# Rescheduling of the value projection and of the FFN weight transposes within the first round, with new PSUM banks for the W_proj transposes

A Trainium2 kernel in raw Bass, reviewed for correctness before it was run.

## The reference

~~~python
import numpy as np
import jax
import jax.numpy as jnp
def _softmax(x, axis=-1):
    return jax.nn.softmax(x, axis=axis)
def _gelu(x):
    return jax.nn.gelu(x, approximate=True)
def _silu(x):
    return jax.nn.silu(x)
def _sigmoid(x):
    return jax.nn.sigmoid(x)
def _layernorm(x, axis=-1, eps=1e-05):
    m = jnp.mean(x, axis=axis, keepdims=True)
    v = jnp.var(x, axis=axis, keepdims=True)
    return (x - m) / jnp.sqrt(v + eps)
def _scatter_add(tgt, idx, src, axis=0):
    return tgt.at[idx].add(src)
def _segment_sum(src, seg, n):
    return jax.ops.segment_sum(src, seg, n)
kernel_name = 'mk_flamingo_gated_d1_seqx_r4_434a43'
def setup_inputs(seed: int=0):
    np.random.seed(seed)
    _w = jnp.asarray
    def _rec_inputs():
        import jax
        import jax.numpy as jnp
        _rk = jax.random.key(seed)
        x = 7.22e-05 + 1 * jax.random.normal(jax.random.fold_in(_rk, 1), (2, 1024, 256), jnp.float32)
        _lenS = 1024 - jax.random.randint(jax.random.fold_in(_rk, 7), (2,), 0, max(1, 1024 // 4) + 1, jnp.int32)
        _lenS2 = 64 - jax.random.randint(jax.random.fold_in(_rk, 8), (2,), 0, max(1, 64 // 4) + 1, jnp.int32)
        _ctx_1024P = jax.random.normal(jax.random.fold_in(_rk, 11), (2, 16, 256), jnp.float32)
        _ctx_1024c = jax.random.dirichlet(jax.random.fold_in(_rk, 511), 0.3 * jnp.ones((16,), jnp.float32), (2, 64))
        _ctx_1024t = jnp.einsum('bsk,bkd->bsd', _ctx_1024c, _ctx_1024P)
        _ctx_1024t = _ctx_1024t * jax.lax.rsqrt(jnp.mean(jnp.square(_ctx_1024t)) + 1e-12) * 0.953939
        ctx_1024 = 4.13588e-05 + 0.999923 * (_ctx_1024t + 0.3 * jax.random.normal(jax.random.fold_in(_rk, 611), (2, 64, 256), jnp.float32))
        _validS = jnp.arange(1024)[None, :] < _lenS[:, None]
        _validS2 = jnp.arange(64)[None, :] < _lenS2[:, None]
        _causal = jnp.tril(jnp.ones((1024, 1024), dtype=bool))
        mask_1x1xSxS2_fk1 = jnp.where(jnp.broadcast_to(_validS2[0:1, None, None, :], (1, 1, 1024, 64)), 1.0, 0.0).astype(jnp.float32)
        _g = jax.random.normal(jax.random.fold_in(_rk, 9001), (2, 1), jnp.float32)
        _g = jnp.sign(_g) * jnp.maximum(jnp.abs(_g), 1.0) + (_g == 0) * 1.0
        g_xattn = _g[0]
        g_ffn = _g[1]
        return (x, ctx_1024, mask_1x1xSxS2_fk1, g_xattn, g_ffn)
    x, ctx_1024, mask_1x1xSxS2_fk1, g_xattn, g_ffn = _rec_inputs()
    def _L0_xattn_setup():
        import jax, jax.numpy as jnp
        import numpy as np
        D_MODEL = 256
        NUM_HEADS = 16
        DEPTH = D_MODEL // NUM_HEADS
        B, S = (4, 512)
        NEG = -1000000000.0
        def _split_heads(x):
            b, s, _ = x.shape
            return x.reshape(b, s, NUM_HEADS, DEPTH).transpose(0, 2, 1, 3)
        key = jax.random.key(seed)
        ks = jax.random.split(key, 12)
        q = jax.random.normal(ks[0], (B, S, D_MODEL), dtype=jnp.float32)
        k = jax.random.normal(ks[1], (B, S, D_MODEL), dtype=jnp.float32)
        v = jax.random.normal(ks[2], (B, S, D_MODEL), dtype=jnp.float32)
        mask = (1.0 - jnp.tril(jnp.ones((S, S), dtype=jnp.float32)))[None, None]
        scale = 1.0 / np.sqrt(D_MODEL)
        Wq = jax.random.normal(ks[3], (D_MODEL, D_MODEL), dtype=jnp.float32) * scale
        Wk = jax.random.normal(ks[4], (D_MODEL, D_MODEL), dtype=jnp.float32) * scale
        Wv = jax.random.normal(ks[5], (D_MODEL, D_MODEL), dtype=jnp.float32) * scale
        Wo = jax.random.normal(ks[6], (D_MODEL, D_MODEL), dtype=jnp.float32) * scale
        bq = jnp.zeros((D_MODEL,), jnp.float32)
        bk = jnp.zeros((D_MODEL,), jnp.float32)
        bv = jnp.zeros((D_MODEL,), jnp.float32)
        bo = jnp.zeros((D_MODEL,), jnp.float32)
        return {'query': q, 'key': k, 'value': v, 'mask': mask, 'Wq': Wq, 'bq': bq, 'Wk': Wk, 'bk': bk, 'Wv': Wv, 'bv': bv, 'Wo': Wo, 'bo': bo}
    _L0_xattn_all = _L0_xattn_setup()
    _L0_xattn_in = {k: v for k, v in _L0_xattn_all.items() if k in ('Wq', 'bq', 'Wk', 'bk', 'Wv', 'bv', 'Wo', 'bo')}
    del _L0_xattn_all
    def _L0_ffn_setup():
        import jax, jax.numpy as jnp
        import numpy as np
        BITS = 8
        LORA_RANK = 16
        LORA_ALPHA = 32
        SCALING = LORA_ALPHA / LORA_RANK
        def fake_quant_weight(w, bits=BITS):
            qmax = 2.0 ** (bits - 1) - 1
            scale = jnp.max(jnp.abs(w)) / qmax
            wq = jnp.clip(jnp.round(w / scale), -qmax - 1, qmax) * scale
            return w + jax.lax.stop_gradient(wq - w)
        def qat_lora_linear(x, W, b, A, B):
            Wq = fake_quant_weight(W)
            base = jnp.einsum('bsi,oi->bso', x, Wq) + b
            lora = jnp.einsum('bsr,or->bso', jnp.einsum('bsi,ri->bsr', x, A), B)
            return base + SCALING * lora
        key = jax.random.key(seed)
        ks = jax.random.split(key, 9)
        d, f = (256, 1024)
        s_in = 1.0 / np.sqrt(d)
        s_ff = 1.0 / np.sqrt(f)
        return {'hidden_states': jax.random.normal(ks[0], (4, 512, d), jnp.float32), 'W_fc': jax.random.normal(ks[1], (f, d), jnp.float32) * s_in, 'b_fc': jnp.zeros((f,), jnp.float32), 'A_fc': jax.random.normal(ks[2], (LORA_RANK, d), jnp.float32) * s_in, 'B_fc': jnp.zeros((f, LORA_RANK), jnp.float32), 'W_proj': jax.random.normal(ks[3], (d, f), jnp.float32) * s_ff, 'b_proj': jnp.zeros((d,), jnp.float32), 'A_proj': jax.random.normal(ks[4], (LORA_RANK, f), jnp.float32) * s_ff, 'B_proj': jnp.zeros((d, LORA_RANK), jnp.float32)}
    _L0_ffn_all = _L0_ffn_setup()
    _L0_ffn_in = {k: v for k, v in _L0_ffn_all.items() if k in ('W_fc', 'b_fc', 'A_fc', 'B_fc', 'W_proj', 'b_proj', 'A_proj', 'B_proj')}
    del _L0_ffn_all
    return {'x': x, 'ctx_1024': ctx_1024, 'mask_1x1xSxS2_fk1': mask_1x1xSxS2_fk1, 'g_xattn': g_xattn, 'g_ffn': g_ffn, 'L0_xattn_Wq': _L0_xattn_in['Wq'], 'L0_xattn_bq': _L0_xattn_in['bq'], 'L0_xattn_Wk': _L0_xattn_in['Wk'], 'L0_xattn_bk': _L0_xattn_in['bk'], 'L0_xattn_Wv': _L0_xattn_in['Wv'], 'L0_xattn_bv': _L0_xattn_in['bv'], 'L0_xattn_Wo': _L0_xattn_in['Wo'], 'L0_xattn_bo': _L0_xattn_in['bo'], 'L0_ffn_W_fc': _L0_ffn_in['W_fc'], 'L0_ffn_b_fc': _L0_ffn_in['b_fc'], 'L0_ffn_A_fc': _L0_ffn_in['A_fc'], 'L0_ffn_B_fc': _L0_ffn_in['B_fc'], 'L0_ffn_W_proj': _L0_ffn_in['W_proj'], 'L0_ffn_b_proj': _L0_ffn_in['b_proj'], 'L0_ffn_A_proj': _L0_ffn_in['A_proj'], 'L0_ffn_B_proj': _L0_ffn_in['B_proj']}
def reference(x, ctx_1024, mask_1x1xSxS2_fk1, g_xattn, g_ffn, L0_xattn_Wq, L0_xattn_bq, L0_xattn_Wk, L0_xattn_bk, L0_xattn_Wv, L0_xattn_bv, L0_xattn_Wo, L0_xattn_bo, L0_ffn_W_fc, L0_ffn_b_fc, L0_ffn_A_fc, L0_ffn_B_fc, L0_ffn_W_proj, L0_ffn_b_proj, L0_ffn_A_proj, L0_ffn_B_proj):
    import jax
    import jax.numpy as jnp
    def _L0_xattn_ref(query, key, value, mask, Wq, bq, Wk, bk, Wv, bv, Wo, bo):
        import jax, jax.numpy as jnp
        import numpy as np
        D_MODEL = 256
        NUM_HEADS = 16
        DEPTH = D_MODEL // NUM_HEADS
        B, S = (4, 512)
        NEG = -1000000000.0
        def _split_heads(x):
            b, s, _ = x.shape
            return x.reshape(b, s, NUM_HEADS, DEPTH).transpose(0, 2, 1, 3)
        q = _split_heads(query @ Wq + bq)
        k = _split_heads(key @ Wk + bk)
        v = _split_heads(value @ Wv + bv)
        scores = jnp.einsum('bhqd,bhkd->bhqk', q, k) / jnp.sqrt(jnp.asarray(DEPTH, q.dtype))
        scores = scores + mask * NEG
        weights = jax.nn.softmax(scores, axis=-1)
        out = jnp.einsum('bhqk,bhkd->bhqd', weights, v)
        out = out.transpose(0, 2, 1, 3).reshape(query.shape[0], -1, D_MODEL)
        return out @ Wo + bo
    def _L0_ffn_ref(hidden_states, W_fc, b_fc, A_fc, B_fc, W_proj, b_proj, A_proj, B_proj):
        import jax, jax.numpy as jnp
        import numpy as np
        BITS = 8
        LORA_RANK = 16
        LORA_ALPHA = 32
        SCALING = LORA_ALPHA / LORA_RANK
        def fake_quant_weight(w, bits=BITS):
            qmax = 2.0 ** (bits - 1) - 1
            scale = jnp.max(jnp.abs(w)) / qmax
            wq = jnp.clip(jnp.round(w / scale), -qmax - 1, qmax) * scale
            return w + jax.lax.stop_gradient(wq - w)
        def qat_lora_linear(x, W, b, A, B):
            Wq = fake_quant_weight(W)
            base = jnp.einsum('bsi,oi->bso', x, Wq) + b
            lora = jnp.einsum('bsr,or->bso', jnp.einsum('bsi,ri->bsr', x, A), B)
            return base + SCALING * lora
        h = qat_lora_linear(hidden_states, W_fc, b_fc, A_fc, B_fc)
        h = jax.nn.gelu(h, approximate=False)
        h = qat_lora_linear(h, W_proj, b_proj, A_proj, B_proj)
        return h
    x = x + jnp.tanh(g_xattn[0]) * _L0_xattn_ref(_layernorm(x, axis=-1), ctx_1024, ctx_1024, mask_1x1xSxS2_fk1, L0_xattn_Wq, L0_xattn_bq, L0_xattn_Wk, L0_xattn_bk, L0_xattn_Wv, L0_xattn_bv, L0_xattn_Wo, L0_xattn_bo)
    x = x + jnp.tanh(g_ffn[0]) * _L0_ffn_ref(_layernorm(x, axis=-1), L0_ffn_W_fc, L0_ffn_b_fc, L0_ffn_A_fc, L0_ffn_B_fc, L0_ffn_W_proj, L0_ffn_b_proj, L0_ffn_A_proj, L0_ffn_B_proj)
    return x
_drawn_inputs = setup_inputs
def setup_inputs(seed=0):
    import zlib
    import numpy as np
    out = dict(_drawn_inputs(seed))
    spreads = {'L0_xattn_bq': (0.0, 0.339),
     'L0_xattn_bk': (0.0, 0.8),
     'L0_xattn_bv': (0.0, 0.1),
     'L0_xattn_bo': (0.0, 0.1),
     'L0_ffn_b_fc': (0.0, 0.1),
     'L0_ffn_B_fc': (0.0, 0.1),
     'L0_ffn_b_proj': (0.0, 0.1),
     'L0_ffn_B_proj': (0.0, 0.1)}
    factors = {}
    for name, (base, spread) in spreads.items():
        noise = np.random.default_rng([zlib.crc32(name.encode()), seed]).standard_normal(out[name].shape)
        drawn = base * np.exp(spread * noise) if base else spread * noise
        out[name] = jnp.asarray(drawn.astype(out[name].dtype))
    for name, factor in factors.items():
        out[name] = (out[name] * factor).astype(out[name].dtype)
    return out
~~~

## The kernel before

This version passed the check below.

Parts that the change does not touch are left out, as marked.

~~~python
from contextlib import ExitStack
import concourse.bass as bass
from concourse import mybir
F32 = mybir.dt.float32
F32R = mybir.dt.float32r
BF16 = mybir.dt.bfloat16
ALU = mybir.AluOpType
ACT = mybir.ActivationFunctionType
AX_X = mybir.AxisListType.X
ABSMAX = bass.bass_isa.ReduceOp.absmax
P = 128
NEG = -1000000000.0
EPS = 1e-5
QMAX = 127.0
ROUNDER = 1.5 * 2.0**23
LORA_SCALING = 2.0
HIDDEN_SLOTS = 4
SHIFT_SLOTS = 4
LAG = 3
HIDDEN_TAIL = 4
EARLY = 2
EXP_AND_LN = "natural_log_exp_and_others"
def before_loop():
    return ([("biasT", 0), ("ctxT", 1), ("kT", 2), ("v", 3)]
            + [(("xT", k), 4 + k) for k in range(2)] + [(("q", m), 6 + m) for m in range(2)])
def weight_products():
    names = ("wfcT0", "wfcT1", "bfcT0", "bfcT1", "aT", "bprojT")
    return [(name, 6 + n % 2) for n, name in enumerate(names)]
def round_products(first, last):
    order = []
    if not first:
        order.append(("t2", 3))
    for u in range(8):
        order.append((("scores", u), u % 2))
        if u >= LAG:
            order.append((("shiftT", u - LAG), 2 + (u - LAG) % 2))
    order += [(("o", 0), 4), (("den", 0), 5)]
    order += [(("shiftT", u), 2 + u % 2) for u in range(8 - LAG, 8)]
    order += [(("o", 1), 4), (("den", 1), 5)]
    order += weight_products() if first else [(("down", t), 6 + t % 2) for t in range(4)]
    if not last:
        order += [(("xT", k), k) for k in range(2)]
    order += [(("proj", t), (4, 5, 2, 3)[t]) for t in range(4)]
    if not last:
        order += [(("q", m), m) for m in range(2)]
    order += [(("x2T", k), 4 + k) for k in range(2)] + [("lora1", 2)]
    order += [(("up", f), (6, 7, 0, 1, 4, 5, 6, 7)[f]) for f in range(8)]
    if first:
        order += [(f"wprojT{n}", n) for n in range(2)]
    return order
def after_loop():
    return [("t2", 3)] + [(("down", t), (6, 7, 4, 5)[t]) for t in range(4)]
def flamingo_block(nc, x, ctx, mask, g_xattn, g_ffn, Wq, bq, Wk, bk, Wv, bv, Wo, bo,
                   W_fc, b_fc, A_fc, B_fc, W_proj, b_proj, A_proj, B_proj, out):
    NB, S, D = x.shape
    KC = ctx.shape[1]
    DH = 16
    H = D // DH
    F = W_fc.shape[0]
    R = A_fc.shape[0]
    KD = D // P
    HH = H // KD
    PAIRS = HH // 2
    HP = P // 2
    QUADS = H // 4
    FC = F // P
    T = 4
    N = T * P
    C = S // N
    CHUNKS = NB * C
    UNITS = KD * T
    SCORE_SCALE = float(DH) ** -0.5
    assert D == 256 and KC == 64 and C == 2 and NB * KC == P and F == 1024 and UNITS == 8 and 4 * DH == HP
    parts, bases, at = {}, {}, [0] * 8
    for name, order, times in (("before", before_loop(), 1), ("first", round_products(True, False), 1),
                               ("body", round_products(False, False), CHUNKS - 2),
                               ("last", round_products(False, True), 1), ("after", after_loop(), 1)):
        uses, place = [0] * 8, {}
        for key, bank in order:
            place[key] = (bank, uses[bank])
            uses[bank] += 1
        parts[name], bases[name] = place, (list(at), uses)
        at = [a + times * n for a, n in zip(at, uses)]
    def bank_of(part, key):
        return parts[part][key][0]
    def prior_uses(part, key, i=0):
        bank, use = parts[part][key]
        base, per_round = bases[part]
        if part == "body":
            return (i - 1) * per_round[bank] + (base[bank] + use)
        return base[bank] + use
    def nth(chunk, per_chunk, k=0):
        return chunk * per_chunk + (k + 1)
    with ExitStack() as stack:
        def sb(name, shape, dt=F32):
            return stack.enter_context(nc.sbuf_tensor(name, shape, dt))
        def sem(name):
            return stack.enter_context(nc.semaphore(name))
# ... lines 99 to 106 left out
        BIASES = KD + QUADS + FC
# ... lines 108 to 119 left out
        wfc_sb, wproj_sb = sb("wfc_sb", [P, FC, D]), sb("wproj_sb", [P, KD, F])
        wfcT = sb("wfcT", [P, KD, F], F32R)
        wprojT = sb("wprojT", [P, FC, D], F32R)
        wmax, wmax_all = sb("wmax", [P, 2]), sb("wmax_all", [P, 2])
        wscale, wscale_inv, lora_gain = sb("wscale", [P, 2]), sb("wscale_inv", [P, 2]), sb("lora_gain", [P, 2])
        ffn_gain = sb("ffn_gain", [P, 1])
        COPIES = 4
        LR = COPIES * R
        LOW = slice(LR // 2, LR)
# ... lines 129 to 158 left out
        ps = stack.enter_context(nc.psum_tensor("ps", [P, 8, 512], F32))
# ... lines 160 to 190 left out
        def bank(part, key):
            return ps[:, bank_of(part, key)]
        def freed(part, key):
            return bank_free[bank_of(part, key)]
        block = stack.enter_context(nc.Block())
# ... lines 196 to 230 left out
        def _(pool):
# ... lines 232 to 294 left out
            def take_round(part, i):
# ... lines 296 to 324 left out
                for f in range(FC):
                    key = ("up", f)
                    pool.wait_ge(hidden_ready, nth(i, FC, f))
                    pool.sem_inc(freed(part, key), 1)
                    nc.gpsimd.tensor_scalar(h_hi[:, f], hidden[:, f % HIDDEN_SLOTS], 1.0, 0.0,
                                            ALU.mult, ALU.add).then_inc(h_hi_ready, 1)
# ... lines 331 to 338 left out
        def _(act):
            for v, row in ((bq, 0), (b_fc, KD + QUADS)):
                rows = v.rearrange("(k p) -> k p", p=P)
                act.dma_start(bias_rows[row:row + rows.shape[0], :], rows).then_inc(bias_loaded, 16)
            for n in range(2):
                act.dma_start(bias_rows[KD:KD + QUADS, n * HP:(n + 1) * HP],
                              bk.rearrange("(g p) -> g p", p=HP)).then_inc(bias_loaded, 16)
            wait_full(act, "before", "ctxT")
            ctx_columns = bank("before", "ctxT")[:, 0:KD * P].rearrange("p (k b n) -> p k b n", k=KD, b=NB)
            nc.scalar.activation(ctxT[:], ctx_columns, ACT.Copy).then_inc(ctxT_ready, 1)
            wait_full(act, "before", "biasT")
            src = bank("before", "biasT")[:, 0:BIASES]
            nc.scalar.activation(bk_cols, src[:, KD:KD + QUADS], ACT.Copy, scale=SCORE_SCALE)
            nc.scalar.activation(bq_cols, src[:, 0:KD], ACT.Copy)
            nc.scalar.activation(bfc_cols, src[:, KD + QUADS:], ACT.Copy).then_inc(bias_ready, 1)
            act.wait_ge(bias_ready, 1)
            act.sem_inc(freed("before", "biasT"), 1)
            wait_full(act, "before", "kT")
            for g in range(QUADS):
                last = nc.scalar.activation(kT[:, g], bank("before", "kT")[:, g * P:(g + 1) * P]
# ... lines 359 to 361 left out
            def normed_transposed(part, i):
                for k in range(KD):
                    key = ("xT", k)
                    wait_full(act, part, key, i)
                    nc.scalar.activation(xnT[:, k], bank(part, key), ACT.Copy).then_inc(freed(part, key), 1)
            def queries_high(part, i):
                for g in range(QUADS):
                    m, row = g // 2, g % 2 * HP
                    key = ("q", m)
                    if g % 2 == 0:
                        wait_full(act, part, key, i)
                    nc.scalar.activation(qT[0:HP, g], bank(part, key)[row:row + HP], ACT.Identity,
                                         bias=bq_cols[row:row + HP, m:m + 1]).then_inc(qhi_ready, 1)
            normed_transposed("before", 0)
            for n in range(2):
                for k in range(KD):
                    last = nc.scalar.activation(ctxT_twice[:, k, :, n], ctx_columns[:, k], ACT.Copy)
            last.then_inc(ctxT_twice_ready, 1)
            act.wait_ge(ctxT_twice_ready, 1)
            act.sem_inc(freed("before", "ctxT"), 1)
            act.wait_ge(gates_loaded, 32)
            nc.scalar.activation(gates_tanh[:], gates[:], ACT.Tanh).then_inc(gates_ready, 1)
            queries_high("before", 0)
            def t2_high(part, i):
                wait_full(act, part, "t2", i)
                nc.scalar.activation(t2[:], bank(part, "t2")[0:LR], ACT.Copy).then_inc(t2hi_ready, 1)
            def take_round(part, i):
                def exponentials(u):
                    m, t = u // T, u % T
                    key = ("shiftT", u)
                    wait_full(act, part, key, i)
                    nc.scalar.activation(probsT[:, m, :, t * P:(t + 1) * P],
                                         bank(part, key).rearrange("p (j n) -> p j n", j=PAIRS), ACT.Exp)\
                        .then_inc(freed(part, key), 1)
                def guess_inverse(m):
                    key = ("den", m)
                    wait_full(act, part, key, i)
                    nc.scalar.activation(den_ln[:], bank(part, key), ACT.Ln).then_inc(den_ln_ready, 1)
                    act.wait_ge(den_ln_ready, nth(i, KD, m))
                    if m == 1:
                        act.wait_ge(oT_ready, nth(i, KD, 0))
                    nc.scalar.activation(den_guess, den_ln[:], ACT.Exp, scale=-1.0).then_inc(den_guessed, 1)
                def unround_weights(n):
                    act.wait_ge(weights_clipped, n + 1)
                    nc.scalar.activation((wfc_int, wproj_int)[n], (wfc_sb, wproj_sb)[n][:], ACT.Copy, bias=-ROUNDER)\
                        .then_inc(wint_ready, 1)
                act.preload_act_table_set(EXP_AND_LN)
                if part != "first":
                    t2_high(part, i)
                for u in range(UNITS - LAG):
                    exponentials(u)
                    if part == "first" and u == 0:
                        unround_weights(0)
                    if part == "first" and u == 2:
                        for n in range(2):
                            key = f"wfcT{n}"
                            wait_full(act, part, key)
                            nc.scalar.activation(wfcT[:, n], bank(part, key).bitcast(BF16), ACT.Copy)\
                                .then_inc(freed(part, key), 1)
                guess_inverse(0)
                for u in range(UNITS - LAG, UNITS):
                    exponentials(u)
                guess_inverse(1)
                if part == "first":
                    for n in range(2):
                        key = f"bfcT{n}"
                        wait_full(act, part, key)
                        nc.scalar.activation(bfcT[:, n * 512:(n + 1) * 512], bank(part, key)[0:LR], ACT.Copy)\
                            .then_inc(freed(part, key), 1)
                if part != "last":
                    normed_transposed(part, i)
                    queries_high(part, i)
                if part == "first":
                    key = "bprojT"
                    wait_full(act, part, key)
                    nc.scalar.activation(bprojT[:], bank(part, key)[0:LR].rearrange("p (n d) -> p n d", n=2),
                                         ACT.Copy).then_inc(freed(part, key), 1)
                for k in range(KD):
                    key = ("x2T", k)
                    wait_full(act, part, key, i)
                    nc.scalar.activation(x2T_hi[:, k], bank(part, key), ACT.Copy).then_inc(x2hi_ready, 1)
                act.preload_act_table(ACT.Gelu)
                wait_full(act, part, "lora1", i)
                nc.scalar.activation(t1[:], bank(part, "lora1")[0:LR], ACT.Copy).then_inc(t1hi_ready, 1)
                for f in range(FC):
                    key = ("up", f)
                    wait_full(act, part, key, i)
                    act.wait_ge(h_split, nth(i, FC, f))
                    nc.scalar.activation(hidden[:, f % HIDDEN_SLOTS], bank(part, key), ACT.Gelu,
                                         bias=bfc_cols[:, f:f + 1], scale=wscale[:, 0:1]).then_inc(hidden_ready, 1)
                    if part == "first":
                        if f == 0:
                            unround_weights(1)
                        if f in (6, 7):
                            n = f - 6
                            key = f"wprojT{n}"
                            wait_full(act, part, key)
                            nc.scalar.activation(wprojT[:, n * FC // 2:(n + 1) * FC // 2],
                                                 bank(part, key).bitcast(BF16).rearrange("p (f d) -> p f d", d=D),
                                                 ACT.Copy).then_inc(freed(part, key), 1)
            take_round("first", 0)
            with act.Fori(1, CHUNKS - 1) as i:
                take_round("body", i)
            take_round("last", CHUNKS - 1)
            t2_high("after", 0)
        @block.vector
        def _(dve):
            steps = [0]
            def step(instruction):
                steps[0] += 1
                instruction.then_inc(vector_step, 1)
                dve.wait_ge(vector_step, steps[0])
            def layernorm_stats(n, src, t):
                instruction = nc.vector.bn_stats(stats[:, n, t], src[:, t])
                if t == T - 1:
                    instruction.then_inc(stats_ready[n], 1)
            def layernorm_moments(n, j):
                dve.wait_ge(stats_ready[n], nth(j, 1))
                dve.sem_inc(stats_waited, 1)
                for t in range(T):
                    last = nc.vector.bn_aggr(moments[:, n, t], stats[:, n, t])
                last.then_inc(moments_ready[n], 1)
            def layernorm_apply(n, src, j):
                dve.wait_ge(moments_ready[n], nth(j, 1))
                dve.wait_ge(rstd_ready[n], nth(j, 1))
                for t in range(T):
                    nc.vector.tensor_scalar(normed[:, n, t], src[:, t], moments[:, n, t, 0:1], rstd[:, n, t:t + 1],
                                            ALU.subtract, ALU.mult).then_inc(normed_ready[n], 1)
            def queries_low(part, i, j, quads=range(QUADS)):
                for g in quads:
                    m, row = g // 2, g % 2 * HP
                    key = ("q", m)
                    dve.wait_ge(qhi_ready, nth(j, QUADS, g))
                    nc.vector.scalar_tensor_tensor(qT[HP:P, g], bank(part, key)[row:row + HP],
                                                   bq_cols[row:row + HP, m:m + 1], qT[0:HP, g].bitcast(F32),
                                                   ALU.add, ALU.subtract).then_inc(qT_ready, 1)
                    if g % 2:
                        dve.wait_ge(qT_ready, nth(j, QUADS, g))
                        dve.sem_inc(freed(part, key), 1)
            dve.sem_inc(h_split, HIDDEN_SLOTS)
            nc.vector.memset(v_blocks[:], 0.0)
            step(nc.vector.memset(pair_ones[:], 0.0))
# ... lines 504 to 513 left out
            nc.vector.tensor_tensor(kT_lo[:], kT[:], kT_hi[:].bitcast(F32), ALU.subtract).then_inc(kT_split, 1)
            dve.sem_inc(freed("before", "kT"), 1)
            dve.wait_ge(consts_ready, 1)
            def keys_high(e):
# ... lines 518 to 543 left out
            def read_a(part):
# ... lines 545 to 552 left out
                nc.vector.tensor_tensor(aprojT[:, :, :, 1], src_proj, aprojT[:, :, :, 0].bitcast(F32), ALU.subtract)\
                    .then_inc(freed(part, "aT"), 1)
            def clip_weights(n):
                flat = (wfc_sb, wproj_sb)[n][:].rearrange("p a d -> p (a d)")
# ... lines 557 to 559 left out
            def t2_low(part, j, i):
                dve.wait_ge(t2hi_ready, nth(j, 1))
                nc.vector.tensor_tensor(t2[LOW], bank(part, "t2")[LOW], t2[LOW].bitcast(F32), ALU.subtract)\
                    .then_inc(freed(part, "t2"), 1)
            def gated_ffn(part, j, t, i):
                key = ("down", t)
                dve.wait_ge(x2_b_ready, nth(j, 1))
                wait_full(dve, part, key, i)
                nc.vector.scalar_tensor_tensor(out_sb[:, t], bank(part, key)[:, 0:D], ffn_gain[:, 0:1],
                                               out_sb[:, t], ALU.mult, ALU.add).then_inc(freed(part, key), 1)
            def take_round(part, i):
                entry, chunk_of_entry = (i // C, i % C) if isinstance(i, int) else (dve.snap(i // C), dve.snap(i % C))
                def mask_scores(u):
# ... lines 573 to 577 left out
                    nc.vector.tensor_tensor(
                        shifted[:, slot], bank(part, key).rearrange("p (h k) -> p h k", h=HH),
                        mask_neg[:, chunk_of_entry * T + u % T].unsqueeze(1).broadcast_to([P, HH, KC]), ALU.add)\
                        .then_inc(freed(part, key), 1)
                def row_maxima(u):
                    slot = u % SHIFT_SLOTS
                    wait_read(dve, part, ("scores", u), i)
                    nc.vector.tensor_reduce(row_max[:, slot], shifted[:, slot], AX_X, ALU.max).then_inc(max_ready, 1)
                def normalise(m):
                    dve.wait_ge(den_guessed, nth(i, KD, m))
                    nc.vector.tensor_tensor(den_fix, bank(part, ("den", m)), den_guess, ALU.mult)\
                        .then_inc(freed(part, ("den", m)), 1)
                    wait_full(dve, part, ("o", m), i)
                    nc.vector.scalar_tensor_tensor(oT[:, m], bank(part, ("o", m)), -1.0, den_guess,
                                                   ALU.mult, ALU.mult).then_inc(freed(part, ("o", m)), 1)
                    wait_read(dve, part, ("den", m), i)
                    wait_read(dve, part, ("o", m), i)
                    nc.vector.scalar_tensor_tensor(oT[:, m], den_fix, 2.0, oT[:, m],
                                                   ALU.subtract, ALU.mult).then_inc(oT_ready, 1)
                def gated_attention():
                    dve.wait_ge(x_bo_ready, nth(i, 1))
                    for t in range(T):
                        key = ("proj", t)
                        wait_full(dve, part, key, i)
                        nc.vector.scalar_tensor_tensor(x2[:, t], bank(part, key)[:, 0:D], gates_tanh[:, 0:1],
                                                       x2[:, t], ALU.mult, ALU.add).then_inc(freed(part, key), 1)
                        if t:
                            wait_read(dve, part, ("proj", t - 1), i)
                            layernorm_stats(1, x2, t - 1)
                    wait_read(dve, part, ("proj", T - 1), i)
                    layernorm_stats(1, x2, T - 1)
                def split_normed_low():
                    for k in range(KD):
                        key = ("x2T", k)
                        dve.wait_ge(x2hi_ready, nth(i, KD, k))
                        nc.vector.tensor_tensor(x2T_lo[:, k], bank(part, key), x2T_hi[:, k].bitcast(F32),
                                                ALU.subtract).then_inc(freed(part, key), 1)
                def split_lora1():
                    key = "lora1"
                    dve.wait_ge(t1hi_ready, nth(i, 1))
                    nc.vector.tensor_tensor(t1[LOW], bank(part, key)[LOW], t1[LOW].bitcast(F32), ALU.subtract)\
                        .then_inc(freed(part, key), 1)
                def split_hidden_low():
                    for f in range(FC):
                        dve.wait_ge(h_hi_ready, nth(i, FC, f))
                        nc.vector.tensor_tensor(h_lo[:, f], hidden[:, f % HIDDEN_SLOTS],
                                                h_hi[:, f].bitcast(F32), ALU.subtract).then_inc(h_split, 1)
                mask_scores(0)
                for u in range(UNITS):
                    if u + 1 < UNITS:
                        mask_scores(u + 1)
                    row_maxima(u)
                    if part == "first" and u == 2:
                        wait_full(dve, "before", "v")
                        step(nc.vector.tensor_tensor(
                            v_twice[:], bank("before", "v").rearrange("p (b d) -> p b d", b=NB),
                            bv_sb[:].unsqueeze(1).broadcast_to([P, NB, D]), ALU.add))
                        dve.sem_inc(freed("before", "v"), 1)
                    if u == 2:
                        v_pairs = v_twice[:, entry, :].rearrange("p (j i d) -> p j i d", i=2, d=DH)
                        nc.vector.tensor_copy(v_blocks[0:KC, :, 0], v_pairs[0:KC, :, 0])
                        nc.vector.tensor_copy(v_blocks[KC:P, :, 1], v_pairs[KC:P, :, 1]).then_inc(v_blocks_ready, 1)
                    if part == "first":
                        if u == 0:
                            clip_weights(0)
                        if u == 1:
                            queries_low("before", 0, 0, (2, 3))
                    else:
                        if u == 1:
                            t2_low(part, i - 1, i)
                        if u == 5:
                            gated_ffn(part, i - 1, 0, i)
                normalise(0)
                if part != "last":
                    dve.wait_ge(x_loaded, 16 * i + 32)
                    for t in range(T):
                        layernorm_stats(0, x_sb, t)
                    layernorm_moments(0, i + 1)
                if part == "first":
                    largest_weights(1)
                if part != "first":
                    gated_ffn(part, i - 1, 1, i)
                if part != "last":
                    layernorm_apply(0, x_sb, i + 1)
                normalise(1)
                if part == "first":
                    weight_scale(1)
                    nc.vector.tensor_scalar(ffn_gain[:], wscale[:, 1:2], gates_tanh[:, 1:2], None, ALU.mult)
                    keys_high(1)
                else:
                    gated_ffn(part, i - 1, 2, i)
                if part == "body":
                    gated_ffn(part, i - 1, 3, i)
                gated_attention()
                layernorm_moments(1, i)
                if part == "first":
                    clip_weights(1)
                if part == "last":
                    gated_ffn(part, i - 1, 3, i)
                if part != "last":
                    queries_low(part, i, i + 1, (0,))
                layernorm_apply(1, x2, i)
                if part == "first":
                    read_a(part)
                if part != "last":
                    queries_low(part, i, i + 1, (1, 2, 3))
# ... lines 684 to 694 left out
        def _(pe):
# ... lines 696 to 756 left out
            def transpose_wfc(part):
                pe.wait_ge(wint_ready, 1)
                for k in range(KD):
                    dst = claim(part, f"wfcT{k}").bitcast(BF16)
                    for f in range(FC):
                        last = nc.tensor.transpose(dst[:, f * P:(f + 1) * P], wfc_int[:, f, k * P:(k + 1) * P],
                                                   ident_bf[:])
                    done(last, part, f"wfcT{k}")
            def transpose_bfc(part):
                pe.wait_ge(lora_prepared, 1)
# ... lines 767 to 773 left out
            def transpose_wproj(part):
                pe.wait_ge(wint_ready, 2)
                for n in range(2):
                    dst = claim(part, f"wprojT{n}").bitcast(BF16)
                    for c in range(FC // 2):
                        f = n * FC // 2 + c
                        for k in range(KD):
                            last = nc.tensor.transpose(dst[:, c * D + k * P:c * D + (k + 1) * P],
                                                       wproj_int[:, k, f * P:(f + 1) * P], ident_bf[:])
                    done(last, part, f"wprojT{n}")
            def transpose_a_and_bproj(part):
                pe.wait_ge(lora_prepared, 2)
# ... lines 786 to 798 left out
            def lora2(part, j, f):
                pe.wait_ge(h_split, nth(j, FC, f + HIDDEN_SLOTS))
                for n, h in enumerate((h_hi, h_lo)):
                    last = nc.tensor.matmul(bank(part, "t2")[0:LR], aprojT[:, f].rearrange("p c a r -> p (c a r)"),
                                            h[:, f], start=(f == 0 and n == 0), stop=(f == FC - 1 and n == 1))
                if f == FC - 1:
                    done(last, part, "t2")
            def down(part, t, i, blocks=range(FC)):
                dst = claim(part, ("down", t), i) if blocks[0] == 0 else bank(part, ("down", t))
                tile = slice(t * P, (t + 1) * P)
                for f in blocks:
                    for n, h in enumerate((h_hi, h_lo)):
                        nc.tensor.matmul(dst[:, 0:D], h[:, f, tile], wprojT[:, f],
                                         start=(f == 0 and n == 0), stop=False)
                if blocks[-1] < FC - 1:
                    return
# ... lines 815 to 818 left out
            def take_round(part, i):
# ... lines 820 to 847 left out
                    dst = claim(part, ("o", m), i)
                    for j in range(PAIRS):
                        last = nc.tensor.matmul(dst[32 * j:32 * j + 32],
                                                v_blocks[:, m * PAIRS + j].rearrange("p i d -> p (i d)"),
                                                probsT[:, m, j], start=True, stop=True)
                    done(last, part, ("o", m))
                def project():
                    pe.wait_ge(oT_ready, nth(i, KD, 1))
                    for t in range(T):
                        dst = claim(part, ("proj", t), i)
                        for m in range(KD):
                            last = nc.tensor.matmul(dst[:, 0:D], oT[:, m, t * P:(t + 1) * P], wo_sb[:, m],
                                                    start=(m == 0), stop=(m == KD - 1))
                        done(last, part, ("proj", t))
                def lora1():
                    if part == "first":
                        wait_read(pe, part, "aT")
                    dst = claim(part, "lora1", i)
                    for v in (x2T_hi, x2T_lo):
                        for k in range(KD):
                            if v is x2T_lo:
                                wait_read(pe, part, ("x2T", k), i)
                            for w in (afcT_hi, afcT_lo):
                                last = nc.tensor.matmul(dst[0:LR], w[:, k].rearrange("p a r -> p (a r)"), v[:, k],
                                                        start=(k == 0 and v is x2T_hi and w is afcT_hi),
                                                        stop=(k == KD - 1 and v is x2T_lo and w is afcT_lo))
                    done(last, part, "lora1")
                def up_high(f):
                    dst = claim(part, ("up", f), i)
                    for k in range(KD):
                        pe.wait_ge(x2hi_ready, nth(i, KD, k))
                        nc.tensor.matmul(dst, wfcT[:, k, f * P:(f + 1) * P], x2T_hi[:, k], start=(k == 0), stop=False)
                def up_low(f):
                    for k in range(KD):
                        nc.tensor.matmul(bank(part, ("up", f)), wfcT[:, k, f * P:(f + 1) * P], x2T_lo[:, k],
                                         start=False, stop=False)
                def up_lora(f):
                    wait_read(pe, part, "lora1", i)
                    done(nc.tensor.matmul(bank(part, ("up", f)), bfcT[:, f * P:(f + 1) * P], t1[:],
                                          start=False, stop=True), part, ("up", f))
                j = i - 1
                next_part = {"first": "body", "body": "body", "last": "after"}[part]
                for u in range(UNITS):
                    scores(u)
                    if u >= LAG:
                        transpose_shifted(u - LAG)
                    if part == "first":
                        if u == 1:
                            values()
                        if u == 5:
                            transpose_wfc(part)
                    else:
                        if u == 1:
                            for f in range(FC - HIDDEN_TAIL, FC):
                                lora2(part, j, f)
                        if u == 3:
                            down(part, 0, i)
                pe.wait_ge(v_blocks_ready, nth(i, 1))
                weighted_values(0)
                for u in range(UNITS - LAG, UNITS):
                    transpose_shifted(u)
                    if part != "first" and u >= UNITS - 2:
                        down(part, 1, i, (range(FC // 2), range(FC // 2, FC))[u - (UNITS - 2)])
                weighted_values(1)
                if part == "first":
                    transpose_bfc(part)
                    pe.wait_ge(wo_loaded, 16)
                else:
                    down(part, 2, i)
                    if part == "body":
                        down(part, 3, i)
                if part != "last":
                    transpose_normed(part, i, "xT", 0, i + 1)
                project()
                if part != "last":
                    queries(part, i)
                else:
                    down(part, 3, i)
                if part == "first":
                    transpose_a_and_bproj(part)
                    pe.wait_ge(k_hi_ready, NB)
                    pe.wait_ge(k_lo_ready, NB)
                transpose_normed(part, i, "x2T", 1, i)
                for f in range(EARLY):
                    up_high(f)
                lora1()
                for f in range(EARLY):
                    up_low(f)
                for f in range(EARLY, FC):
                    up_high(f)
                    up_low(f)
                    up_lora(f - EARLY)
                    if f == HIDDEN_TAIL:
                        claim(next_part, "t2", i + 1)
                    if f >= HIDDEN_TAIL:
                        lora2(next_part, i, f - HIDDEN_TAIL)
                    if part == "first" and f == 6:
                        transpose_wproj(part)
                for f in range(FC - EARLY, FC):
                    up_lora(f)
                if part == "first":
                    wait_read(pe, part, "wprojT1")
            take_round("first", 0)
            with pe.Fori(1, CHUNKS - 1) as i:
                take_round("body", i)
            take_round("last", CHUNKS - 1)
            j = CHUNKS - 1
            for f in range(FC - HIDDEN_TAIL, FC):
                lora2("after", j, f)
            for t in range(T):
                down("after", t, 0)
_INS = ["x", "ctx_1024", "mask_1x1xSxS2_fk1", "g_xattn", "g_ffn",
        "L0_xattn_Wq", "L0_xattn_bq", "L0_xattn_Wk", "L0_xattn_bk", "L0_xattn_Wv", "L0_xattn_bv",
        "L0_xattn_Wo", "L0_xattn_bo", "L0_ffn_W_fc", "L0_ffn_b_fc", "L0_ffn_A_fc", "L0_ffn_B_fc",
        "L0_ffn_W_proj", "L0_ffn_b_proj", "L0_ffn_A_proj", "L0_ffn_B_proj"]
def kernel(**inputs):
    import numpy as np
    import concourse.bacc as bacc
    from concourse.bass_utils import run_bass_kernel_spmd
    nc = bacc.Bacc("TRN2", target_bir_lowering=False, num_devices=1)
    arrays, args = {}, []
    for name in _INS:
        a = np.ascontiguousarray(inputs[name])
        arrays[f"in_{name}"] = a
        args.append(nc.dram_tensor(f"in_{name}", a.shape, mybir.dt.from_np(a.dtype), kind="ExternalInput").ap())
    shape = arrays["in_x"].shape
    out = nc.dram_tensor("out_0", shape, F32, kind="ExternalOutput").ap()
    flamingo_block(nc, *args, out)
    r = run_bass_kernel_spmd(nc, [arrays], core_ids=[0])
    return r.results[0]["out_0"]
~~~

## The change

The change moves one-off set-up work off the start of the first round. The value projection runs later among the score units, and the block-diagonal `v_blocks` are built at unit `V_BLOCKS_AT = 5`. The W_fc transposes move behind the second `weighted_values`. The W_proj transposes start one hidden block earlier, in banks 2 and 0, which are idle by then, so that the first round's score pipeline fills sooner and its tail is shorter.

~~~diff
--- before.py
+++ after.py
@@ -18,8 +18,9 @@
 SHIFT_SLOTS = 4
 LAG = 3
 HIDDEN_TAIL = 4
 EARLY = 2
+V_BLOCKS_AT = 5
 EXP_AND_LN = "natural_log_exp_and_others"
 def before_loop():
     return ([("biasT", 0), ("ctxT", 1), ("kT", 2), ("v", 3)]
             + [(("xT", k), 4 + k) for k in range(2)] + [(("q", m), 6 + m) for m in range(2)])
@@ -45,9 +46,9 @@
         order += [(("q", m), m) for m in range(2)]
     order += [(("x2T", k), 4 + k) for k in range(2)] + [("lora1", 2)]
     order += [(("up", f), (6, 7, 0, 1, 4, 5, 6, 7)[f]) for f in range(8)]
     if first:
-        order += [(f"wprojT{n}", n) for n in range(2)]
+        order += [("wprojT0", 2), ("wprojT1", 0)]
     return order
 def after_loop():
     return [("t2", 3)] + [(("down", t), (6, 7, 4, 5)[t]) for t in range(4)]
 def flamingo_block(nc, x, ctx, mask, g_xattn, g_ffn, Wq, bq, Wk, bk, Wv, bv, Wo, bo,
@@ -411,19 +412,18 @@
                 for u in range(UNITS - LAG):
                     exponentials(u)
                     if part == "first" and u == 0:
                         unround_weights(0)
-                    if part == "first" and u == 2:
-                        for n in range(2):
-                            key = f"wfcT{n}"
-                            wait_full(act, part, key)
-                            nc.scalar.activation(wfcT[:, n], bank(part, key).bitcast(BF16), ACT.Copy)\
-                                .then_inc(freed(part, key), 1)
                 guess_inverse(0)
                 for u in range(UNITS - LAG, UNITS):
                     exponentials(u)
                 guess_inverse(1)
                 if part == "first":
+                    for n in range(2):
+                        key = f"wfcT{n}"
+                        wait_full(act, part, key)
+                        nc.scalar.activation(wfcT[:, n], bank(part, key).bitcast(BF16), ACT.Copy)\
+                            .then_inc(freed(part, key), 1)
                     for n in range(2):
                         key = f"bfcT{n}"
                         wait_full(act, part, key)
                         nc.scalar.activation(bfcT[:, n * 512:(n + 1) * 512], bank(part, key)[0:LR], ACT.Copy)\
@@ -451,10 +451,10 @@
                                          bias=bfc_cols[:, f:f + 1], scale=wscale[:, 0:1]).then_inc(hidden_ready, 1)
                     if part == "first":
                         if f == 0:
                             unround_weights(1)
-                        if f in (6, 7):
-                            n = f - 6
+                        if f in (5, 6):
+                            n = f - 5
                             key = f"wprojT{n}"
                             wait_full(act, part, key)
                             nc.scalar.activation(wprojT[:, n * FC // 2:(n + 1) * FC // 2],
                                                  bank(part, key).bitcast(BF16).rearrange("p (f d) -> p f d", d=D),
@@ -626,15 +626,15 @@
                 for u in range(UNITS):
                     if u + 1 < UNITS:
                         mask_scores(u + 1)
                     row_maxima(u)
-                    if part == "first" and u == 2:
+                    if part == "first" and u == V_BLOCKS_AT:
                         wait_full(dve, "before", "v")
                         step(nc.vector.tensor_tensor(
                             v_twice[:], bank("before", "v").rearrange("p (b d) -> p b d", b=NB),
                             bv_sb[:].unsqueeze(1).broadcast_to([P, NB, D]), ALU.add))
                         dve.sem_inc(freed("before", "v"), 1)
-                    if u == 2:
+                    if u == V_BLOCKS_AT:
                         v_pairs = v_twice[:, entry, :].rearrange("p (j i d) -> p j i d", i=2, d=DH)
                         nc.vector.tensor_copy(v_blocks[0:KC, :, 0], v_pairs[0:KC, :, 0])
                         nc.vector.tensor_copy(v_blocks[KC:P, :, 1], v_pairs[KC:P, :, 1]).then_inc(v_blocks_ready, 1)
                     if part == "first":
@@ -891,12 +891,10 @@
                     scores(u)
                     if u >= LAG:
                         transpose_shifted(u - LAG)
                     if part == "first":
-                        if u == 1:
+                        if u == 4:
                             values()
-                        if u == 5:
-                            transpose_wfc(part)
                     else:
                         if u == 1:
                             for f in range(FC - HIDDEN_TAIL, FC):
                                 lora2(part, j, f)
@@ -909,8 +907,9 @@
                     if part != "first" and u >= UNITS - 2:
                         down(part, 1, i, (range(FC // 2), range(FC // 2, FC))[u - (UNITS - 2)])
                 weighted_values(1)
                 if part == "first":
+                    transpose_wfc(part)
                     transpose_bfc(part)
                     pe.wait_ge(wo_loaded, 16)
                 else:
                     down(part, 2, i)
@@ -940,9 +939,9 @@
                     if f == HIDDEN_TAIL:
                         claim(next_part, "t2", i + 1)
                     if f >= HIDDEN_TAIL:
                         lora2(next_part, i, f - HIDDEN_TAIL)
-                    if part == "first" and f == 6:
+                    if part == "first" and f == 5:
                         transpose_wproj(part)
                 for f in range(FC - EARLY, FC):
                     up_lora(f)
                 if part == "first":
~~~

## The check

The check is the build for the chip, then a run in the instruction-level simulator with its race detector on. The run must end, and the outputs must be finite and agree with the reference within bounds. The ways it can end:

A. it passes
B. a data race: two accesses to the same memory (SBUF, PSUM or DRAM) that nothing orders, a PSUM bank conflict among them
C. a semaphore race: a wait that different increments can meet, or an increment or clear that is not ordered with a wait and can change what the wait sees
D. deadlock or hang: instructions wait on each other for ever, whether the build finds the cycle, the simulator stops, or the run times out
E. NaN or inf turns up in an output or on the way
F. wrong values: finite, but they differ from the reference by more than the check allows
G. a read of memory that was never written or still holds another tile's data, or an access out of bounds
H. the build refuses the kernel: no space, an operand or instruction that the hardware rules do not allow, or a check of the builder such as low-precision accumulation
I. the chip stops the program with an error

## The review, before the run

PSUM is handed out per bank. The order lists give each product a bank and a use number. From the visible calls, `claim` on the PE waits for `bank_free` to reach `prior_uses`, `wait_full` waits for the product, and `freed` is incremented after the last read. The scheme works only if the PE claims a bank in the listed order and each earlier use can be freed without the PE going past the next claim.

**Bank 3 in the first round (least trust).**
- `before_loop()` still has `("v", 3)`, and `shiftT(u)` lies in bank `2 + u % 2`, so `shiftT(1)` is in bank 3.
- After "before", `at[3]` is 1. `prior_uses("first", ("shiftT", 1))` is therefore 1, and its claim waits for `bank_free[3] >= 1`.
- The only increment that can meet this wait is `dve.sem_inc(freed("before", "v"), 1)`.

PE order before the change:
- `values()` ran at u = 1, and DVE freed `v` at its u = 2, after `mask_scores(3)`.
- `scores(3)` precedes `transpose_shifted(1)` on the PE, which comes at u = 4. That was sound.

PE order after the change, at u = 4:
- The PE issues `scores(4)`, then `transpose_shifted(1)`, then `values()`.
- The claim of bank 3 for `shiftT(1)` comes before the instructions that produce `v`. DVE cannot pass `wait_full(dve, "before", "v")` until `values()` has run, so the PE waits for work that sits behind it in its own queue.

There is a second cycle, independent of where `values()` stands:
- DVE now frees `v` at u = `V_BLOCKS_AT` = 5, after `mask_scores(6)`, which needs `scores(6)`.
- The PE issues `scores(6)` at u = 6, after `transpose_shifted(1)` at u = 4. Putting `values()` back at u = 1 would not break this cycle.

State at the stop:
- PE waits on `bank_free[3] >= 1` inside u = 4.
- DVE has done `mask_scores(4)` and waits in `mask_scores(5)` for `scores(5)`.
- ACT has done `exponentials(0)` and waits for `shiftT(1)`.
- Nothing else increments `bank_free[3]`: ACT frees `shiftT(1)` only after it is full.

The body of `claim` is not shown. If it did not wait, `shiftT(1)` and `v` would collide in bank 3, but the pairing of `freed` with `prior_uses` leaves little room for that.

**Other moves, checked.**
- Banks 6 and 7: the listed order is `q`, `wfcT`, `bfcT`, `aT`/`bprojT`, `up`. The PE still claims in that order with `transpose_wfc` just before `transpose_bfc`. ACT now reads `wfcT` just before `bfcT`, after `guess_inverse(1)`, which needs only products the PE issued earlier. Safe.
- `wprojT0` in bank 2 follows `lora1`, which is freed by `split_lora1`. Safe.
- `wprojT1` in bank 0 follows `up(2)`. `up_lora(2)` is issued at f = 4, the transposes come at f = 5, and Pool frees the bank from `hidden_ready`. ACT reads at f = 5 and 6 on in-order products, and `unround_weights(1)` came at f = 0. Safe.
- The closing `wait_read(pe, part, "wprojT1")` still covers both halves, since ACT reads `wprojT0` first.
- Later bases follow from the lists, so the move of one use from bank 1 to bank 2 is counted.
- `v_blocks` in body rounds: DVE writes at u = 5, and the PE waits for `v_blocks_ready >= i + 1` after its score loop, so `scores(6)` and `scores(7)` do not depend on it. Body rounds have no `v` in PSUM. Safe.
- `step` counts stay in DVE program order. No shape, dtype or arithmetic changes, so numerics are as before.

The hazard lies in the first round before any output is written. No new unordered access comes before the stall.

Chances: A 2, B 2, C 1, D 93, E 0.5, F 0.5, G 0.5, H 0.4, I 0.1.

Forecast: D.

## The result

The version deadlocked.

~~~text
DeadlockException: Deadlock detected!
simulate(): machine quiescent with 27 timeline(s) still parked — deadlock:
  core 0 I-1394: parked on DeviceAcquire { device: Engine { engine: PE, component: WAIT_STAGE }, role: OTHER, parts: DeviceParts { mask: 65535, mode: 0 } }
  core 0 I-1394: parked on SemWait { wait: SyncWait { sync_type: semaphore, id: 111, ant_name: Some("bank_free3"), wait_mode: sem_ge_imm, wait_value: Some(1), wait_reg: None }, receive_overhead_ns: 29 }
  core 0 I-1395: parked on DeviceAcquire { device: Engine { engine: PE, component: WAIT_STAGE }, role: OTHER, parts: DeviceParts { mask: 65535, mode: 0 } }
  core 0 I-1396: parked on DeviceAcquire { device: Engine { engine: PE, component: WAIT_STAGE }, role: OTHER, parts: DeviceParts { mask: 65535, mode: 0 } }
  core 0 I-1397: parked on DeviceAcquire { device: Engine { engine: PE, component: WAIT_STAGE }, role: OTHER, parts: DeviceParts { mask: 65535, mode: 0 } }
  core 0 I-1399: parked on DeviceAcquire { device: Engine { engine: PE, component: WAIT_STAGE }, role: OTHER, parts: DeviceParts { mask: 65535, mode: 0 } }
  core 0 I-150: parked on SemWait { wait: SyncWait { sync_type: semaphore, id: 166, ant_name: Some("max_ready"), wait_mode: sem_ge_imm, wait_value: Some(5), wait_reg: None }, receive_overhead_ns: 35 }
  core 0 I-152: parked on DeviceAcquire { device: Engine { engine: Pool, component: WAIT_STAGE }, role: OTHER, parts: DeviceParts { mask: 65535, mode: 0 } }
  core 0 I-154: parked on DeviceAcquire { device: Engine { engine: Pool, component: WAIT_STAGE }, role: OTHER, parts: DeviceParts { mask: 65535, mode: 0 } }
  core 0 I-156: parked on DeviceAcquire { device: Engine { engine: Pool, component: WAIT_STAGE }, role: OTHER, parts: DeviceParts { mask: 65535, mode: 0 } }
  core 0 I-158: parked on DeviceAcquire { device: Engine { engine: Pool, component: WAIT_STAGE }, role: OTHER, parts: DeviceParts { mask: 65535, mode: 0 } }
  core 0 I-398: parked on SemWait { wait: SyncWait { sync_type: semaphore, id: 103, ant_name: Some("bank_full3"), wait_mode: sem_ge_imm, wait_value: Some(2), wait_reg: None }, receive_overhead_ns: 8 }
  core 0 I-400: parked on DeviceAcquire { device: Engine { engine: Activation, component: WAIT_STAGE }, role: OTHER, parts: DeviceParts { mask: 65535, mode: 0 } }
  core 0 I-402: parked on DeviceAcquire { device: Engine { engine: Activation, component: WAIT_STAGE }, role: OTHER, parts: DeviceParts { mask: 65535, mode: 0 } }
  core 0 I-404: parked on DeviceAcquire { device: Engine { engine: Activation, component: WAIT_STAGE }, role: OTHER, parts: DeviceParts { mask: 65535, mode: 0 } }
[cut]
~~~

## The repair

A later version passed the same check. Against the failing version:

~~~diff
--- before.py
+++ after.py
@@ -16,20 +16,20 @@
 LORA_SCALING = 2.0
 HIDDEN_SLOTS = 4
 SHIFT_SLOTS = 4
 LAG = 3
 HIDDEN_TAIL = 4
 EARLY = 2
 V_BLOCKS_AT = 5
 EXP_AND_LN = "natural_log_exp_and_others"
 def before_loop():
-    return ([("biasT", 0), ("ctxT", 1), ("kT", 2), ("v", 3)]
-            + [(("xT", k), 4 + k) for k in range(2)] + [(("q", m), 6 + m) for m in range(2)])
+    return ([("biasT", 0), ("ctxT", 1), ("kT", 2)] + [(("xT", k), 4 + k) for k in range(2)] + [("v", 4)]
+            + [(("q", m), 6 + m) for m in range(2)])
 def weight_products():
     names = ("wfcT0", "wfcT1", "bfcT0", "bfcT1", "aT", "bprojT")
     return [(name, 6 + n % 2) for n, name in enumerate(names)]
 def round_products(first, last):
     order = []
     if not first:
         order.append(("t2", 3))
     for u in range(8):
         order.append((("scores", u), u % 2))
~~~

## Why

**The lines.** `before_loop()` lists `("v", 3)`, and `round_products` gives `shiftT(u)` bank `2 + u % 2`, so `shiftT(1)` also lies in bank 3. Use 0 of bank 3 is `v` and use 1 is `shiftT(1)`, so `prior_uses("first", ("shiftT", 1))` is 1. The entries for bank 3 in the order lists were not changed, but the issuing order was: `values()` moved from `u == 1` to `u == 4`, and DVE's release of `v` moved from `u == 2` to `u == V_BLOCKS_AT`, which is 5.

**Code order.**
- PE at u = 4 issues `scores(4)`, then `transpose_shifted(1)` with its claim of bank 3, then `values()`. At u = 5 it issues `scores(5)`.
- DVE at u = 4 runs `mask_scores(5)`, then `row_maxima(4)`. At u = 5 it runs `mask_scores(6)`, then `row_maxima(5)`, then `wait_full(dve, "before", "v")`, then `dve.sem_inc(freed("before", "v"), 1)`.

**Who waits for whom.**
- The PE waits at the claim for `bank_free3` to reach 1. Only DVE's `sem_inc` at u = 5 can raise it.
- To get there DVE must first pass `mask_scores(5)`, which needs `scores(5)`. That lies behind the claim on the PE.
- `values()`, which DVE would need next, also lies behind the claim. Either dependence alone closes a cycle.

**The message.**
- I-1394 on the PE waits for `bank_free3` at `wait_value: Some(1)`, which is the claim of `shiftT(1)`.
- I-398 waits for `bank_full3` at 2. Uses of bank 3 are counted with `v` as the first, so this is ACT in `exponentials(1)`.
- The wait for `max_ready` at 5, with Pool instructions parked around it, asks for the fifth maximum, from `row_maxima(4)`. DVE comes to that only after `mask_scores(5)`.

**The repair.** `before_loop()` moves `v` from bank 3 to bank 4, after `("xT", 0)`.
- `shiftT(1)` is now the first use of bank 3, its prior count is 0, and the claim no longer depends on `v`. Both cycles are gone.
- In bank 4, `v` waits for `xT(0)`. ACT frees that in `normed_transposed("before", 0)`, ahead of its first round.
- The next user of bank 4 is `("o", 0)`. The PE claims it after its loop over units, and after `pe.wait_ge(v_blocks_ready, nth(i, 1))`. By then `values()` and `scores(6)` have been issued, so DVE can reach u = 5 and free `v`.
- Within banks 3 and 4 the list again agrees with the order of issue, so this is a cure and not a silenced check. The position of `v` after `xT(0)` in the list matters. The `q` entries keep their banks and use numbers.

Everything else in the change stays in the repaired version, which passed. The move of `transpose_wfc`, the new banks of `wprojT0` and `wprojT1`, and the earlier `transpose_wproj` therefore did not cause the stop. The late `values()` and `V_BLOCKS_AT = 5` are harmless with `v` in its new place in bank 4.

Another repair (not run) would keep `v` in bank 3, with `values()` back at u = 1 and `V_BLOCKS_AT` at 2 or 3. Restoring `values()` to u = 1 alone would leave the cycle through `scores(5)` (not run).

**Not settled.** The bodies of `claim` and `mask_scores` are partly or wholly left out, and the visible part of the message shows no line for DVE. DVE may have stopped on `scores(5)`, or on the slot in `shifted` that `transpose_shifted(1)` would free. Both lead back to the same claim.

## On a chip

The same cycle would hang a chip, because the waits and increments are in the kernel's own code and nothing outside it raises `bank_free3`. The Trainium skill, in "Debugging Trainium Hangs", names an unsatisfiable set of semaphore waits as a cause of kernel hangs and says such a run ends in an execution timeout. No chip run is shown.

## The review in hindsight

The review was right in letter and cause. The deciding step was to compare the order list with the order of issue: `shiftT(1)` has one prior use in bank 3, and "The claim of bank 3 for `shiftT(1)` comes before the instructions that produce `v`." It named the semaphore and the value that the tool later printed, and ACT's wait for `shiftT(1)`.

It also saw that "Putting `values()` back at u = 1 would not break this cycle", which the code order bears out.

The two cycles that it names, through `wait_full(dve, "before", "v")` and through `mask_scores(6)`, are both real dependences, though DVE does not get as far as either point. It stops one trip earlier, before `row_maxima(4)`, as the wait for `max_ready` at 5 indicates. The review's own list of states has this right, with DVE in `mask_scores(5)`, so the shorter cycle through `scores(5)` was there to be named.

The moves that it called safe are all kept in the repaired version, which passed.

## What to carry to other kernels

When buffers or PSUM banks are granted by a fixed list of uses, moving a producer or a release means checking that list again: the claims of any one bank must be issued in the order listed for that bank. For every claim, find the one increment that satisfies it, and list what the releasing engine must pass before it. If any of that lies behind the claim in the claiming engine's own queue, the kernel hangs. Check the release as well as the producer, since each can close a cycle by itself.
